# A change to a kernel

A Trainium2 kernel in raw Bass. Each change is traced through the code before it is run; then its result is given, and at the end why.

## The inputs

From the reference program:

~~~python
kernel_name = 'mk_macaron_d1_jaxref_r4_7463c1'
~~~

The reference program's inputs, by name, type and shape:

~~~text
L0_attn_x: float32 [4, 1024, 256]
L0_attn_Wq: float32 [256, 256]
L0_attn_bq: float32 [256]
L0_attn_Wk: float32 [256, 256]
L0_attn_bk: float32 [256]
L0_attn_Wv: float32 [256, 256]
L0_attn_bv: float32 [256]
L0_attn_Wo: float32 [256, 256]
L0_attn_bo: float32 [256]
L0_attn_J_attn: float32 [16, 16, 16]
L0_attn_lambda_attn: float32 []
L0_ffn_Wg: float32 [256, 8]
L0_ffn_W_in: float32 [8, 256, 1024]
L0_ffn_W_out: float32 [8, 512, 256]
~~~

## The kernel

This version passes the check below. Parts that the changes do not touch are left out, as marked.

~~~python
from contextlib import ExitStack
import concourse.bass as bass
from concourse import mybir
F32 = mybir.dt.float32
F32R = mybir.dt.float32r
BF16 = mybir.dt.bfloat16
I32 = mybir.dt.int32
ALU = mybir.AluOpType
ACT = mybir.ActivationFunctionType
AX = mybir.AxisListType
P = 128
BATCH, SEQ, D = 4, 1024, 256
TOK = BATCH * SEQ
NT = TOK // P
KD = D // P
# ... lines 16 to 29 left out
class Kit:
# ... lines 31 to 48 left out
    def sems_until(self, ctx, prefix, names):
        some = [ctx.enter_context(self.nc.semaphore(f"{prefix}_{n}")) for n in names.split()]
# ... lines 51 to 53 left out
        for sems in [*self.kept.values(), self.passing]:
# ... lines 55 to 58 left out
    def sems(self, prefix, names):
        return [self.sem(f"{prefix}_{n}") for n in names.split()]
def chain(kit, eng, sem):
    def link(ins):
        kit.steps[sem] = kit.steps.get(sem, 0) + 1
# ... lines 64 to 72 left out
    link.done = 0
# ... lines 74 to 76 left out
    kit.steps[sem] = kit.steps.get(sem, 0) + trips * steps
# ... lines 78 to 95 left out
HEADS, HD = 16, 16
GH = 4
NG = HEADS // GH
HP = 32
HV = HD + 1
PACK = 6 * HD
KT = SEQ // P
QC = 512
# ... lines 104 to 200 left out
        last = pe.matmul(out, mean[:, k, u * P:(u + 1) * P], wo[:, k, :], start=(k == 0), stop=(k == KD - 1))
# ... lines 202 to 204 left out
def route(kit, c, r, x_dram, wg_dram, w_in_dram, w_out_dram, xn_dram, sum_dram, held, tail=None):
    nc, x, wg = kit.nc, c["x"], c["wg"]
    CH, G = 2, NT // 4
    U = NT // CH
    PIECES = 4
# ... lines 210 to 212 left out
    with ExitStack() as ctx:
# ... lines 214 to 246 left out
        stats_done = kit.sem(f"r{r}_stats_done")
# ... lines 248 to 264 left out
        held.update(list_ready=list_ready, w_split=w_split, sums_out=sums_out)
# ... lines 266 to 272 left out
        def sync(sp):
# ... lines 274 to 288 left out
            sp.dma_start(sum_dram.rearrange("(t p) d -> p t d", p=P), x[:].rearrange("p (t d) -> p t d", d=D)).then_inc(sums_out, 16)
# ... lines 290 to 292 left out
        def gpsimd(pool):
# ... lines 294 to 296 left out
            if tail:
# ... lines 298 to 300 left out
                nc.gpsimd.affine_select(out=spreader[:], in_=spreader[:], compare_op=ALU.is_ge, fill=0.0,
                                        base=HD - 1, pattern=[[-1, P]], channel_multiplier=HD).then_inc(spreader_made, 1)
# ... lines 303 to 318 left out
            pool.wait_ge(rows_out, 16 * (NT // 4))
# ... lines 320 to 323 left out
        def vector(dve):
            link = chain(kit, dve, "dve_step")
            def variances(part):
                tiles = PARTS[part]
                variance_of(nc, link, c["stats"][:, tiles, :], [a[:, tiles] for a in tmp], root_ready)
            def deviations(part):
                tiles = PARTS[part]
                rstd_of(nc, link, c["stats"][:, tiles, :], rstd[:, tiles], shift[:, tiles], [a[:, tiles] for a in tmp],
                        root_done, part + 1).then_inc(deviated, 1)
            def normalize(g):
                for t in range(g * 4, g * 4 + 4):
                    nc.vector.tensor_scalar(xn[:, t * D:(t + 1) * D], x[:, t * D:(t + 1) * D], rstd[:, t:t + 1],
                                            shift[:, t:t + 1], ALU.mult, ALU.add).then_inc(normed, 1)
            def add_pair(v):
# ... lines 338 to 340 left out
                nc.vector.tensor_tensor(xt, y_at[v % NY], xt, ALU.add).then_inc(y_read, 1)
            def pair_stats(v):
                dve.wait_ge(y_read, v + 1)
                for t in range(IN_ATTENTION + 2 * v, IN_ATTENTION + 2 * v + 2):
                    tile_stats(nc, c, t).then_inc(stats_done, 1)
# ... lines 346 to 350 left out
            if tail:
# ... lines 352 to 366 left out
                dve.wait_ge(stats_done, 2 * PAIRS)
# ... lines 368 to 378 left out
                dve.wait_ge(stats_done, NT - IN_ATTENTION)
# ... lines 380 to 384 left out
            else:
                nc.vector.memset(lgT_ps[:], 0.0).then_inc(blank, 1)
                for part, tiles in enumerate(PARTS):
                    for t in range(NT)[tiles]:
                        if t % (NT // 4) == 0:
                            dve.wait_ge(c["x_in"][t // (NT // 4)], 16)
                        tile_stats(nc, c, t).then_inc(stats_done, 1)
                    dve.wait_ge(stats_done, tiles.stop)
# ... lines 393 to 463 left out
            def late_columns(z):
                kts = slice(z * N, (z + 1) * N)
                if z >= 2:
                    dve.wait_ge(lane_made, z)
                    dve.wait_ge(piece_read, PIECES + z - 1)
# ... lines 469 to 478 left out
            dve.wait_ge(piece_read, PIECES)
# ... lines 480 to 482 left out
            dve.wait_ge(piece_read, 2 * PIECES)
            tokens(slice(ST, SLOTS), late_ps[:, 0:LATE], late_ps[:, LATE:])
        def scalar(act):
            if r == 0:
                nc.scalar.dma_start(c["wg"][:], wg_dram.rearrange("(k p) e -> p k e", p=P)).then_inc(c["wg_in"], 16)
            def roots(part):
                tiles = PARTS[part]
                act.wait_ge(root_ready, part + 1)
                nc.scalar.activation(rstd[:, tiles], tmp[2][:, tiles], ACT.Sqrt, scale=1.0 / D).then_inc(root_done, 1)
# ... lines 492 to 561 left out
            for z in range(PIECES):
                act.wait_ge(is_made, z + 2)
                if z >= 2:
                    act.wait_ge(piece_read, PIECES + z - 1)
# ... lines 566 to 671 left out
def experts(kit, c, r, w_in_dram, w_out_dram, xn_dram, sum_dram, held):
    nc = kit.nc
    with ExitStack() as ctx:
# ... lines 675 to 715 left out
        def gpsimd(pool):
            last_row = nc.gpsimd.to_reg(TOK - 1)
            def send(e, ci):
                c0, n = CHUNKS[ci]
                for j in range(c0 // P, (c0 + n) // P):
# ... lines 721 to 723 left out
                    nc.gpsimd.indirect_dma_start(sum_dram, bass.IndirectOffsetOnAxis(ap=sum_row[:, at:at + 1], axis=0), res[j][:], None,
                                                 bounds_check=last_row, oob_is_err=False, compute_op=ALU.add).then_inc(added, 16)
# ... lines 726 to 745 left out
        def vector(dve):
            dve.sem_inc(o_done, O0)
            link = chain(kit, dve, "dve_step")
            def rows_and_choices():
# ... lines 750 to 752 left out
                link(nc.vector.tensor_scalar(second, numbers[:], float((NUMBER0 + NT) * P), None, ALU.is_ge))
                link(nc.vector.tensor_scalar(first, second, -1.0, 1.0, ALU.mult, ALU.add))
                nc.vector.tensor_tensor(sum_row[:], none[:], held["token"][:], ALU.add).then_inc(list_ready, 1)
# ... lines 756 to 760 left out
            def body(i, u, more, first=False):
# ... lines 762 to 783 left out
                def gates():
# ... lines 785 to 788 left out
                    nc.vector.tensor_tensor(both[:], of[:, :, D], of[:, :, D + 1], ALU.add).then_inc(gate_parts, 1)
# ... lines 790 to 795 left out
                    nc.vector.tensor_tensor(by_choice[0][:], by_choice[0][:], by_choice[1][:], ALU.add).then_inc(gate_parts, 1)
# ... lines 797 to 887 left out
        def tensor(pe):
            pe.sem_inc(s_lo_done, 1)
            pe.sem_inc(res_ready, RES0)
            def transposes(e, u, tile, ci, chunks=CHUNKS, sems=SLOTS_IN):
                c0, n = chunks[ci]
                pe.wait_ge(slots_in[u][sems[ci]], (tile + 1) * 16 * (n // P))
# ... lines 894 to 899 left out
            def body(i, u, more, first=False):
                e = i * 2 + u
                chunks = FIRST_CHUNKS if first else CHUNKS
                def up(ci, between={}):
# ... lines 904 to 907 left out
                    for f in range(KF):
# ... lines 909 to 911 left out
                        for half, bank, done in ((0, a_ps, a_done), (KF, g_ps, g_done)):
# ... lines 913 to 918 left out
                            last.then_inc(done, 1)
# ... lines 920 to 957 left out
FIRST_LATER = SEQ // QC
ALL_HALVES = BATCH * SEQ // QC
def projections(kit, ctx, w):
    sb = lambda n, s, dt=F32: kit.sb(f"q_{n}", s, dt, ctx)
    with ExitStack() as over:
        some = lambda n, s: kit.sb(f"q_{n}", s, F32R, over)
        weights = {"hi": some("w_hi", [P, PROJ_W + KD * P]), "lo": some("w_lo", [P, PROJ_W + KD * P]),
                   "tq_hi": some("tq_hi", [P, QC]), "tq_lo": some("tq_lo", [P, QC])}
    means = [sb(f"mean_of{i}", [P, KD, QC]) for i in range(4)]
    sb("rest", [P, QC])
    proj = {"w": w, "loads": 3 + 2 * KD + 2 + 1, **weights, "means": means,
            "bias": sb("bias", [P, 3, KD]), "shift": sb("shift", [P, NT]), "rstd": sb("rstd", [P, NT]),
# ... lines 970 to 976 stand in the diff
def jt(a, g):
    return a[:, PROJ_W + g * P:PROJ_W + (g + 1) * P]
Q_HI, T_HI, Q_LO, T_LO, K_HI, TK_HI, K_LO, TK_LO = range(8)
HALF, OUTS = GH * HD, 2 * 16
# ... lines 981 to 994 stand in the diff
    w, loaded = proj["w"], proj["in"]
    for m, name in enumerate(("WqT", "WkT", "WvT")):
        eng.dma_start(proj["raw"][:, m * KD * D:(m + 1) * KD * D].rearrange("p (k e) -> p k e", k=KD),
                      w[name].rearrange("(k p) e -> p k e", p=P)).then_inc(loaded, 16)
    for m, name in enumerate(("bq", "bk")):
        for k in range(KD):
            eng.dma_start(proj["bias"][:, m, k:k + 1], w[name][k * P:(k + 1) * P].rearrange("(p o) -> p o", o=1)).then_inc(loaded, 16)
    eng.dma_start(proj["bv"][:], w["bv"].partition_broadcast(P)).then_inc(loaded, 16)
    eng.dma_start(proj["lam"][:], w["lam"].partition_broadcast(P)).then_inc(loaded, 16)
    eng.dma_start(proj["raw"][:, PROJ_W:].rearrange("p (g e) -> p g e", g=KD),
                  w["J"].rearrange("g p e -> p g e")).then_inc(loaded, 16)
def load_group(eng, group, packs, v_dram, gi, sem):
    qp, kp, vg = group
    rows = packs.rearrange("n a (r j) c -> n (a r) (j c)", j=GH)[bass.ds(gi, 1), :, :]
    for t, to, at, n in ((qp, 0, 0, 4 * HD), (qp, 4 * HD, 0, 2 * HD), (kp, 0, 4 * HD, 2 * HD), (kp, 2 * HD, 4 * HD, 4 * HD)):
        eng.dma_start(t[to:to + n, :, :].rearrange("p j c -> p (j c)").bitcast(F32),
                      rows[:, at:at + n, :].rearrange("o p c -> (o p) c")).then_inc(sem, 16)
    eng.dma_start(vg[:].rearrange("p t h c -> p (t h c)"), v_dram[gi, :, :, :].rearrange("p t c -> p (t c)")).then_inc(sem, 16)
GROUP_LOADS = 5
def group_tiles(kit, ctx, u):
    return (kit.sb(f"a_qp{u}", [PACK + 1, GH, SEQ], F32R, ctx), kit.sb(f"a_kp{u}", [PACK + 1, GH, SEQ], F32R, ctx),
            kit.sb(f"a_vg{u}", [P, KT, GH, HV], F32, ctx))
def project(kit, c, passing, proj, sum_dram, packs, v_dram, group, group_in):
    nc, x = kit.nc, c["x"]
    U = QC // P
    with ExitStack() as ctx:
        sb = lambda n, s, dt=F32: kit.sb(f"q_{n}", s, dt, ctx)
        ps = lambda n, s: kit.ps(f"q_{n}", s, ctx)
        shift, rstd, vals, raw = proj["shift"], proj["rstd"], proj["vals"], proj["raw"]
        tmp = [sb(f"tmp{i}", [P, NT]) for i in range(4)]
        w_hi, w_lo, bias, bv, lam = (proj[n] for n in ("hi", "lo", "bias", "bv", "lam"))
        stage = [sb(f"stage{u}", [P, D]) for u in range(U)]
        x_hi, x_lo = ([sb(f"{n}{u}", [P, KD, QC], F32R) for u in range(2)] for n in ("x_hi", "x_lo"))
        full = {n: [sb(f"{n}{u}", [P, QC]) for u in range(KD)] for n in ("q", "tq", "t", "k", "tk")}
        tq_hi, tq_lo = ([proj[n], sb(f"{n}1", [P, QC], F32R)] for n in ("tq_hi", "tq_lo"))
        pack = [sb(f"pack{u}", [P, 8, QC], F32R) for u in range(KD)]
        tp = ps("tp", [P, KD, QC])
        y_ps = [ps(f"y{u}", [P, QC]) for u in range(2)]
        t_ps = [ps(f"t{u}", [P, QC]) for u in range(KD)]
        v_ps = [ps(f"v{u}", [P, QC]) for u in range(2)]
        (stats_done, v_ready, root_ready, root_done, normed, tposed, x_hi_done, x_lo_done,
         y_done, full_done, hi_done, lo_done, tq_rest, t_done, t_read, v_done, v_read, v_out, pool_lo) = kit.sems_until(
            passing, "q", "stats_done v_ready root_ready root_done normed tposed x_hi_done x_lo_done "
            "y_done full_done hi_done lo_done tq_rest t_done t_read v_done v_read v_out pool_lo")
        q_out, k_out = kit.sems_until(passing, "q_q_out", "0 1"), kit.sems_until(passing, "q_k_out", "0 1")
# ... lines 1040 to 1066 stand in the diff
                pool.wait_ge(v_ready, 1)
                nc.gpsimd.memset(vals[:, :, :, :, HD:HD + 1], 1.0).then_inc(v_ready, 1)
                pool.wait_ge(v_ready, 2)
                nc.gpsimd.memset(group[1][PACK:PACK + 1, :, :].bitcast(F32), 1.0).then_inc(v_ready, 1)
                pool.wait_ge(v_ready, 3)
                for i in HALVES:
                    for g in range(KD):
                        for n, (name, hi, lo) in enumerate((("q", Q_HI, Q_LO), ("k", K_HI, K_LO), ("tk", TK_HI, TK_LO))):
                            pool.wait_ge(hi_done, i * 10 + g * 5 + (1, 3, 4)[n])
                            nc.gpsimd.tensor_tensor(pack[g][:, lo, :], full[name][g][:], pack[g][:, hi, :].bitcast(F32),
                                                    ALU.subtract).then_inc(pool_lo, 1)
# ... lines 1078 to 1094 stand in the diff
                    dve.wait_ge(tposed, i + 1)
                    for u in range(U):
                        t = i * U + u
                        nc.vector.tensor_scalar(stage[u][:], x[:, bass.ds(t * D, D)],
                                                rstd[:, bass.ds(t, 1)], shift[:, bass.ds(t, 1)],
                                                ALU.mult, ALU.add).then_inc(normed, 1)
                def x_rest(i, half):
                    dve.wait_ge(x_hi_done, i + 1)
                    nc.vector.tensor_tensor(x_lo[half][:], tp[:], x_hi[half][:].bitcast(F32), ALU.subtract).then_inc(x_lo_done, 1)
                def splits(i, g):
                    for n, (name, to) in enumerate((("q", pack[g][:, Q_HI, :]), ("tq", tq_hi[g][:]),
                                                    ("k", pack[g][:, K_HI, :]), ("tk", pack[g][:, TK_HI, :]))):
                        dve.wait_ge(full_done, 8 + i * 8 + g * 4 + n + 1)
                        if name in "qk":
                            kit.part(dve)
                            dve.wait_ge((q_out if name == "q" else k_out)[g], OUTS + i * OUTS)
# ... lines 1111 to 1115 left out
                def tangents(i, g):
                    dve.wait_ge(t_done, i * 2 + g + 1)
                    dve.wait_ge(lo_done, i * 2 + 2)
                    nc.vector.tensor_scalar(full["t"][g][:], t_ps[g][:], lam[:, 0:1], None, ALU.mult).then_inc(t_read, 1)
                    dve.wait_ge(t_read, i * 2 + g + 1 + 2)
                    nc.vector.tensor_copy(pack[g][:, T_HI, :], full["t"][g][:]).then_inc(hi_done, 1)
                    dve.wait_ge(hi_done, i * 10 + g * 5 + 5)
                    nc.vector.tensor_tensor(pack[g][:, T_LO, :], full["t"][g][:], pack[g][:, T_HI, :].bitcast(F32),
                                            ALU.subtract).then_inc(lo_done, 1)
                def body():
                    for half in range(2):
                        i = half
# ... lines 1128 to 1167 stand in the diff
                    nc.scalar.copy(x_hi[half][:], tp[:]).then_inc(x_hi_done, 1)
                def body():
                    for half in range(2):
                        i = half
                        for g in range(KD):
                            if g == 1 and i + 1 < FIRST_LATER:
                                x_high(i + 1, 1 - half)
                            for m in range(2):
# ... lines 1176 to 1181 stand in the diff
                                    nc.scalar.activation(full["q"][g][:], y_ps[n % 2][:], ACT.Identity, bias=bias[:, 2, g:g + 1],
                                                         scale=0.25).then_inc(full_done, 1)
                                else:
                                    nc.scalar.activation(full["k"][g][:], y_ps[n % 2][:], ACT.Identity,
# ... lines 1186 to 1200 stand in the diff
                    for z, (a, b) in enumerate(terms):
                        last = nc.tensor.matmul(out, a, b, start=(z == 0), stop=(z == len(terms) - 1))
                    last.then_inc(last_sem, 1)
                def transposes(i):
                    pe.wait_ge(x_lo_done, i + 1)
                    for u in range(U):
                        pe.wait_ge(normed, i * U + u + 1)
                        for k in range(KD):
# ... lines 1209 to 1218 left out
                def tangents(i, g):
                    pe.wait_ge(tq_rest, 2 + i * 2 + g + 1)
                    pe.wait_ge(t_read, i * 2 + 2)
                    split_product(t_ps[g][:], [(jt(w_hi, g), tq_hi[g][:]), (jt(w_hi, g), tq_lo[g][:]),
                                               (jt(w_lo, g), tq_hi[g][:])], t_done)
                def values(i, half, u):
                    pe.wait_ge(v_read, i * U + u + 1)
                    split_product(v_ps[u % 2][:, 0:D], [(a[half][:, k, u * P:(u + 1) * P], wt(b, 2, k, 0, D)) for k in range(KD)
                                                        for a, b in ((x_hi, w_hi), (x_lo, w_hi), (x_hi, w_lo))], v_done)
                def body():
                    for half in range(2):
                        i = half
                        go_on = i + 1 < FIRST_LATER
                        first_products(i, half)
                        if go_on:
                            transposes(i + 1)
# ... lines 1235 to 1248 stand in the diff
    late = lambda n: [kit.sb(f"p_{n}{z}", [P, KD, QC], F32, ctx) for z in range(2)]
    return {"wo": kit.sb("p_wo", [P, KD, D], F32, ctx), "mean": late("mean"), "inv": late("inv"),
            "mean_third": late("mean_third"), "inv_third": late("inv_third"), "pad": kit.sb("p_pad", [P, 2 * P // 8], F32, ctx)}
def attend(kit, c, proj, sum_dram, packs, v_dram, o_dram, inv_dram, wo_dram, bo_dram, group, group_in):
    nc, x = kit.nc, c["x"]
    GROUPS = BATCH * NG
    NB = 3
    def diagonal(k0):
# ... lines 1257 to 1265 left out
    with ExitStack() as ctx:
# ... lines 1267 to 1273 left out
        wts = [sb(f"wts{u}", [P, GH, 2 * QC]) for u in range(2)]
# ... lines 1275 to 1278 left out
        w_hi, w_lo, bias, bv, lam, vals, tq_hi, tq_lo = (proj[n] for n in ("hi", "lo", "bias", "bv", "lam", "vals", "tq_hi", "tq_lo"))
        with ExitStack() as over:
            x_hi, x_lo = (kit.sb(f"a_{n}", [P, KD, QC], F32R, over) for n in ("x_hi", "x_lo"))
        means = proj["means"] + tail["mean_third"]
        invs = [sb(f"inv{z}", [P, KD, QC]) for z in range(2)] * 2 + tail["inv_third"]
        held_sums = vals[:].rearrange("p g u h c -> p (g u h c)")
        bo, sums, divisors = bv, held_sums[0:EARLY, 0:QC], held_sums[:, QC:QC + PER_LANE]
        room = x[:].rearrange("p (a c) -> p a c", c=QC)
        pack = room[:, 0:8, :].bitcast(F32R)
# ... lines 1288 to 1293 left out
        (made, bo_in, scored, weighed, cleared, mixed, maxed, max_read, topped, turned, negated, o_taken,
         bo_added, sums_in, inverted, inv_out) = kit.sems(
            "a", "made bo_in scored weighed cleared mixed maxed max_read topped turned negated o_taken bo_added sums_in inverted inv_out")
        (normed, tposed, x_hi_done, x_rest, y_done, full_done, xh_in, high, low, t_done, t_full, v_done, v_read, v_out, q_out, k_out, blank) = kit.sems(
            "b", "normed tposed x_hi_done x_rest y_done full_done xh_in high low t_done t_full v_done v_read v_out q_out k_out blank")
        x_back = kit.sems("b_x_back", "0 1 2 3")
        wo_in, averaged, out_done, out_read, stats_done = kit.sems("c", "wo_in averaged out_done out_read stats_done")
        mean_in, tail_in = kit.sems("c_mean_in", "0 1 2 3") * 2, kit.sems("c_tail_in", "0 1")
        loaded = [group_in] + kit.sems("a_loaded", "1 2")
        row_in = kit.sems("a_row_in", "0 1 2 3")
        stored = kit.sems("a_stored", "0 1")
# ... lines 1305 to 1308 left out
        SHARE = [2] * (NS * GH)
        Q, PER_GROUP, LEAD, LAG = NS * GH, GH * NU, NU, 4
# ... lines 1311 to 1322 left out
        LATER = range(FIRST_LATER, ALL_HALVES)
# ... lines 1324 to 1326 left out
        BO_FROM, BO_TILES = HOSTS + 1, NT // (GROUPS - HOSTS - 2) // 2
# ... lines 1328 to 1331 left out
        def half_in(g):
            return FIRST_LATER + 1 + g // 2
# ... lines 1334 to 1338 left out
        def first_events():
            some = []
            for at, event in enumerate(EVENTS[:after_units[PER_GROUP + LEAD]]):
                some += [what[:1] + (FIRST_LATER,) + what[1:] for what in IN_FIRST.get(at, ())]
# ... lines 1343 to 1357 left out
        def nth(i, g=0):
            return (i - FIRST_LATER) * KD + g
        def groups(body):
            for g in range(GROUPS):
                body(g, g % NB)
        with nc.Block() as block:
            @block.sync
            def _(sp):
                def next_groups(g, u):
                    sp.wait_ge(mixed, MIX0 + (g + 1) * NS)
                    load_group(nc.sync, tiles[u], packs, v_dram, g + NB, loaded[u])
                for ch in range(2):
                    sp.sem_inc(stored[ch], OUT0)
                def packs_out(i, g):
                    sp.wait_ge(low, nth(i, g) * 5 + 4)
                    send_pack(sp, packs, pack, i, g, slice(K_HI, 8), k_out)
                    sp.wait_ge(low, nth(i, g) * 5 + 5)
                    send_pack(sp, packs, pack, i, g, slice(0, K_HI), q_out)
                def values_out(i):
                    sp.wait_ge(v_read, (i + 1 - FIRST_LATER) * U_HALF)
                    send_values(sp, v_dram, vals, i, v_out)
                def next_half(i):
                    sp.wait_ge(tposed, nth(i))
                    load_half(sp, xh, sum_dram, i, xh_in)
                def all_out(i):
                    sp.wait_ge(q_out, nth(i + 1) * OUTS)
                    sp.wait_ge(k_out, nth(i + 1) * OUTS)
                    sp.wait_ge(v_out, (i + 1 - FIRST_LATER) * NG * 16)
                for out, n in proj["outs"]:
                    sp.wait_ge(out, n)
                load_group(nc.sync, tiles[0], packs, v_dram, 0, loaded[0])
                next_half(FIRST_LATER + 1)
                packs_out(FIRST_LATER, 0)
                load_group(nc.sync, tiles[1], packs, v_dram, 1, loaded[1])
                values_out(FIRST_LATER)
                load_group(nc.sync, tiles[2], packs, v_dram, 2, loaded[2])
                packs_out(FIRST_LATER, 1)
# ... lines 1395 to 1406 left out
                for q in range(4):
                    rows = slice(q * TOK // 4, (q + 1) * TOK // 4)
                    sp.dma_start(x[:, q * NT // 4 * D:(q + 1) * NT // 4 * D].rearrange("p (t d) -> p t d", d=D),
                                 sum_dram[rows, :].rearrange("(t p) d -> p t d", p=P)).then_inc(x_back[q], 16)
# ... lines 1411 to 1419 left out
                for g in range(HOSTS, GROUPS - NG - 1):
# ... lines 1421 to 1423 left out
                all_stored(GROUPS - NG)
                sp.dma_start(sums, of_heads(o_dram)[0:EARLY // 2, HD, :, :]).then_inc(sums_in, 16)
                next_groups(GROUPS - NG - 1, (GROUPS - NG - 1) % NB)
# ... lines 1427 to 1433 left out
                next_groups(GROUPS - NG, (GROUPS - NG) % NB)
# ... lines 1435 to 1443 left out
                third = (BATCH - 1) * HEADS
# ... lines 1445 to 1455 left out
            def _(pool):
# ... lines 1457 to 1460 left out
                def split(i, g, some):
# ... lines 1462 to 1466 left out
                def queries(i, g):
                    if nth(i, g):
                        pool.wait_ge(q_out, nth(i, g) * OUTS)
                    pool.wait_ge(full_done, nth(i, g) * 4 + 2)
                    split(i, g, ((0, full[1], tq_hi[:], tq_lo[:]), (1, full[0], pack[:, Q_HI, :], pack[:, Q_LO, :])))
                def keys(i, g):
# ... lines 1473 to 1475 left out
                    split(i, g, ((2, full[2], pack[:, K_HI, :], pack[:, K_LO, :]), (3, full[3], pack[:, TK_HI, :], pack[:, TK_LO, :])))
                def tangents(i, g):
                    pool.wait_ge(t_full, nth(i, g) + 1)
                    split(i, g, ((4, full[1], pack[:, T_HI, :], pack[:, T_LO, :]),))
# ... lines 1480 to 1484 left out
                def add_bo(g, n):
                    t0 = ((g - BO_FROM) * 2 + n) * BO_TILES
                    if g == BO_FROM and n == 0:
                        pool.wait_ge(bo_in, 16)
                    pool.wait_ge(x_back[t0 // (NT // 4)], 16)
                    nc.gpsimd.tensor_tensor(xv[:, t0:t0 + BO_TILES, :], xv[:, t0:t0 + BO_TILES, :],
                                            bo[:].unsqueeze(1).to_broadcast([P, BO_TILES, D]), ALU.add).then_inc(bo_added, 1)
# ... lines 1492 to 1500 left out
                pool.wait_ge(low, nth(FIRST_LATER + 1) * 5)
# ... lines 1502 to 1504 left out
                def body(g, u):
                    for s in range(NS):
                        for z, (kt, col, q0, w, lead) in enumerate(on_diagonal(s)):
                            if z == 0:
                                pool.wait_ge(weighed, 2 + g * NS * GH + (s + 1) * GH)
                                kit.part(pool)
                            block_w = wts[(u * NS + s) % 2][:, :, col:col + P]
                            nc.gpsimd.affine_select(out=block_w, in_=block_w, compare_op=ALU.is_ge, fill=0.0, base=0,
                                                    pattern=[[0, GH], [1, P]], channel_multiplier=-1).then_inc(cleared, 1)
# ... lines 1514 to 1527 left out
            def _(dve):
                dve.wait_ge(made, 1)
                dve.sem_inc(turned, 2)
                def norm(i):
                    if nth(i):
                        dve.wait_ge(xh_in, (i - FIRST_LATER) * 16)
                    for u in range(U_HALF):
                        t = i * U_HALF + u
                        here = xh[:, u * D:(u + 1) * D]
                        nc.vector.tensor_scalar(here, here if nth(i) else x[:, t * D:(t + 1) * D], proj["rstd"][:, t:t + 1],
                                                proj["shift"][:, t:t + 1], ALU.mult, ALU.add).then_inc(normed, 1)
                def rest_of_x(i, k, at):
                    dve.wait_ge(x_hi_done, nth(i, k) + 1)
                    nc.vector.tensor_tensor(x_lo[:, k, :], m_ps[at][:], x_hi[:, k, :].bitcast(F32), ALU.subtract).then_inc(x_rest, 1)
                def add_bias(i, u, at):
                    if nth(i):
                        dve.wait_ge(v_out, (i - FIRST_LATER) * NG * 16)
                    else:
                        dve.wait_ge(*proj["outs"][-1])
                    dve.wait_ge(v_done, (i - FIRST_LATER) * U_HALF + u + 1)
                    nc.vector.tensor_tensor(vals[:, :, u, :, 0:HD], m_ps[at][:, 0:D].rearrange("p (g h c) -> p g h c", h=GH, c=HD),
                                            bv[:].rearrange("p (g h c) -> p g h c", h=GH, c=HD), ALU.add).then_inc(v_read, 1)
                def seen(n, h, z, at):
# ... lines 1551 to 1555 left out
                    if (qt + 1) * P == part * QC + width:
                        kit.part(dve)
                        nc.vector.tensor_tensor_reduce(products, products, c["mask"][:, QC - width:], 1.0, MASKED,
                                                       ALU.add, ALU.max, top).then_inc(max_read, 1)
                    else:
                        nc.vector.reduce_max(top, products, AX.X).then_inc(max_read, 1)
                    if z == NU - 1:
                        dve.wait_ge(max_read, m + 1)
                        dve.wait_ge(turned, n * GH + h + 1)
                        nc.vector.reduce_max(tops[h % 2][:], parts[h % 2][:], AX.X).then_inc(topped, 1)
                        dve.wait_ge(topped, n * GH + h + 1)
                def add_out(t, at):
# ... lines 1568 to 1574 left out
                    nc.vector.tensor_tensor(xt, m_ps[at][:, 0:D], xt, ALU.add).then_inc(out_read, 1)
                    dve.wait_ge(out_read, t + 1)
                    tile_stats(nc, c, t).then_inc(stats_done, 1)
# ... lines 1578 to 1608 left out
                dve.wait_ge(stats_done, IN_ATTENTION)
            @block.scalar
            def _(act):
                act.sem_inc(mixed, 2)
                def negate(n, h):
                    act.wait_ge(turned, n * GH + h + 1 + 2)
# ... lines 1615 to 1619 left out
                def row(n, h):
                    act.wait_ge(negated, n * GH + h + 1)
# ... lines 1622 to 1639 left out
                def tangents(i, g, at):
                    act.wait_ge(t_done, nth(i, g) + 1)
                    act.wait_ge(low, nth(i, g) * 5 + 2)
                    nc.scalar.activation(full[1], m_ps[at][:], ACT.Copy, scale=lam[:, 0:1]).then_inc(t_full, 1)
                def high_of_x(i, k, at):
                    if nth(i):
                        act.wait_ge(y_done, nth(i) * 2)
                        act.wait_ge(v_done, (i - FIRST_LATER) * U_HALF)
# ... lines 1648 to 1657 left out
                def body(g, u):
                    for s in range(NS):
                        for j in range(GH):
                            q = s * GH + j
                            act.wait_ge(scored, g * NS * GH + q + 1)
# ... lines 1663 to 1687 left out
            def _(pe):
                pe.sem_inc(weighed, 2)
                pe.sem_inc(o_taken, 1)
                def free_bank(event):
# ... lines 1692 to 1695 left out
                    if what == "turn":
                        pe.wait_ge(negated, last[0] * GH + last[1] + 1)
                    elif what == "max":
                        pe.wait_ge(max_read, last[0] * PER_GROUP + last[1] * NU + last[2] + 1)
                    elif what == "x":
                        pe.wait_ge(x_rest, nth(*last[1:]) + 1)
# ... lines 1702 to 1707 left out
                    else:
                        pe.wait_ge(v_read, (last[1] - FIRST_LATER) * U_HALF + last[2] + 1)
# ... lines 1710 to 1713 left out
                def turn_x(i, k, at):
                    pe.wait_ge(normed, (i - FIRST_LATER + 1) * U_HALF)
# ... lines 1716 to 1718 left out
                def queries_or_keys(i, g, m, at):
                    if (g, m) == (0, 0):
                        pe.wait_ge(x_rest, nth(i + 1))
                    split_product(m_ps[at][:], [(wt(a, m, k, g * P, P), b[:, k, :]) for k in range(KD)
                                                for a, b in ((w_hi, x_hi), (w_hi, x_lo), (w_lo, x_hi))]).then_inc(y_done, 1)
                def tangents(i, g, at):
                    pe.wait_ge(low, nth(i, g) * 5 + 1)
                    split_product(m_ps[at][:], [(jt(w_hi, g), tq_hi[:]), (jt(w_hi, g), tq_lo[:]), (jt(w_lo, g), tq_hi[:])]).then_inc(t_done, 1)
                def values(i, u, at):
                    split_product(m_ps[at][:, 0:D], [(a[:, k, u * P:(u + 1) * P], wt(b, 2, k, 0, D)) for k in range(KD)
                                                     for a, b in ((x_hi, w_hi), (x_lo, w_hi), (x_hi, w_lo))]).then_inc(v_done, 1)
# ... lines 1730 to 1747 left out
                def turn(n, h):
                    pe.wait_ge(topped, n * GH + h + 1)
# ... lines 1750 to 1759 left out
                def score(g, u, s, j):
# ... lines 1761 to 1764 left out
                    pe.wait_ge(weighed, g * NS * GH + q + 1)
# ... lines 1766 to 1770 left out
                def mix(g, u, s, blocks, done):
                    ch = STEPS[s][0]
                    for kt, col, q0, w, lead in blocks:
# ... lines 1774 to 1777 left out
                        for j in range(GH):
                            pe.wait_ge(weighed, 2 + g * NS * GH + s * GH + j + 1)
# ... lines 1780 to 1807 left out
def program(nc, x, w, out):
    with ExitStack() as ctx:
        kit = Kit(nc, ctx)
        c = constants(kit)
        scratch = lambda name, shape: nc.dram_tensor(name, shape, F32, kind="Internal").ap()
        xn_dram = scratch("normalized", (TOK, ROW))
        sum_dram = scratch("sums", (TOK, D))
        packs = scratch("packs", (BATCH * NG, 8, GH * HD, SEQ))
        v_dram = scratch("values", (BATCH * NG, P, KT, GH * HV))
# ... lines 1817 to 1844 left out
        with ExitStack() as first:
            for name, width in (("rank_i", EXP), ("spots_i", P), ("lane_i", 1)):
                c[name] = kit.sb(name, [P, width], I32, first)
            c["x_in"] = kit.sems("const_x_in", "0 1 2 3")
            c["wg_in"], c["made"] = kit.sems("const", "wg_in made")
            mixture(0, sum_dram)
        with ExitStack() as passing:
            with ExitStack() as attention:
                group = group_tiles(kit, attention, 0)
                group_in = kit.sem("a_loaded_0")
                proj = projections(kit, attention, w)
# ... lines 1856 to 1861 left out
def kernel(**inputs):
# ... lines 1863 to 1866 left out
    arrays = {"x": a("L0_attn_x").reshape(TOK, D), "Wg": a("L0_ffn_Wg"), "W_in": a("L0_ffn_W_in"), "W_out": a("L0_ffn_W_out"),
# ... lines 1868 to 1879 left out
    arrays = {n: np.ascontiguousarray(v) for n, v in arrays.items()}
# ... lines 1881 to 1886 left out
~~~

## The check

Each version is built for the chip and then run in the instruction-level simulator with its race detector on. The run must end, and the outputs must be finite and agree with the reference within bounds. A version can fail by a data race, a semaphore race, a deadlock, NaN or inf, wrong values, a read of memory that it has not written, or a refusal by the build. The simulator fills memory that was never written with NaN and refuses most reads of bytes that still belong to an earlier tile.

## Change 1, to the kernel above

~~~diff
--- before.py
+++ after.py
@@ -970,7 +970,7 @@
             "vals": sb("vals", [P, NG, U_HALF, GH, HV]),
             "bv": sb("bv", [P, D]), "lam": sb("lam", [P, 1])}
     proj["in"], proj["split"] = kit.sems("q", "w_in w_split")
-    proj["x_in"] = kit.sems("q_x_in", "0 1 2 3")
+    proj["x_in"] = kit.sems("q_x_in", "0 1 2 3 4")
     return proj
 def wt(a, m, k, e0, n):
     return a[:, (m * KD + k) * D + e0:(m * KD + k) * D + e0 + n]
@@ -981,14 +981,14 @@
 def load_half(eng, xh, sum_dram, i, sem):
     eng.dma_start(xh.rearrange("p (t d) -> p t d", d=D),
                   sum_dram[i * QC:(i + 1) * QC, :].rearrange("(t p) d -> p t d", p=P)).then_inc(sem, 16)
-def send_pack(eng, packs, pack, i, g, arrays, out):
+def send_pack(eng, packs, pack, i, g, arrays, out, sides=(0, 1)):
     b, half = divmod(i, SEQ // QC)
-    for z in range(2):
+    for z in sides:
         eng.dma_start(packs[b * NG + 2 * g + z, :, :, half * QC:(half + 1) * QC].rearrange("a p c -> p a c")[:, arrays, :],
                       pack[z * HALF:(z + 1) * HALF, arrays, :].bitcast(F32)).then_inc(out, 16)
-def send_values(eng, v_dram, vals, i, out):
+def send_values(eng, v_dram, vals, i, out, groups=range(NG)):
     b, half = divmod(i, SEQ // QC)
-    for g in range(NG):
+    for g in groups:
         eng.dma_start(v_dram[b * NG + g, :, half * U_HALF:(half + 1) * U_HALF, :].rearrange("p t c -> p (t c)"),
                       vals[:, g, :, :, :].rearrange("p u h c -> p (u h c)")).then_inc(out, 16)
 def load_projections(eng, proj):
@@ -1040,27 +1040,34 @@
         proj["outs"] = [(out, OUTS + FIRST_LATER * OUTS) for out in q_out + k_out] + [(v_out, 16 + FIRST_LATER * NG * 16)]
         BT = NT // BATCH
         HALVES = range(FIRST_LATER)
+        PIECES = [(0, U), (U, BT)] + [(b * BT, (b + 1) * BT) for b in range(1, BATCH)]
         with nc.Block() as block:
             @block.sync
             def _(sp):
                 rows = lambda a: a.rearrange("p (t d) -> p t d", d=D)
-                def reload(b):
-                    sp.dma_start(rows(x[:])[:, b * BT:(b + 1) * BT, :],
-                                 sum_dram[b * SEQ:(b + 1) * SEQ, :].rearrange("(t p) d -> p t d", p=P)).then_inc(proj["x_in"][b], 16)
+                def reload(z):
+                    t0, t1 = PIECES[z]
+                    sp.dma_start(rows(x[:])[:, t0:t1, :],
+                                 sum_dram[t0 * P:t1 * P, :].rearrange("(t p) d -> p t d", p=P)).then_inc(proj["x_in"][z], 16)
                 reload(0)
                 load_projections(sp, proj)
-                for b in range(1, BATCH):
-                    reload(b)
+                for z in range(1, len(PIECES)):
+                    reload(z)
                 for sem, n in ((pool_lo, 6), (tq_rest, 2), (lo_done, 2), (t_read, 2), (full_done, 8), (v_out, 16)) + tuple((out, OUTS) for out in q_out + k_out):
                     sp.sem_inc(sem, n)
                 for i in HALVES:
                     for g in range(KD):
                         sp.wait_ge(pool_lo, 6 + (i + 1) * 6 - (3 if g == 0 else 0))
                         send_pack(sp, packs, pack[g], i, g, slice(K_HI, 8), k_out[g])
+                        last = (i, g) == (FIRST_LATER - 1, KD - 1)
+                        if last:
+                            sp.wait_ge(v_read, (i + 1) * U + 2)
+                            send_values(sp, v_dram, vals, i, v_out, range(NG // 2))
                         sp.wait_ge(lo_done, 2 + (i + 1) * 2 - (1 if g == 0 else 0))
-                        send_pack(sp, packs, pack[g], i, g, slice(0, K_HI), q_out[g])
-                    sp.wait_ge(v_read, (i + 1) * U + 2)
-                    send_values(sp, v_dram, vals, i, v_out)
+                        send_pack(sp, packs, pack[g], i, g, slice(0, K_HI), q_out[g], (0,) if last else (0, 1))
+                    if not last:
+                        sp.wait_ge(v_read, (i + 1) * U + 2)
+                        send_values(sp, v_dram, vals, i, v_out)
             @block.gpsimd
             def _(pool):
                 nc.gpsimd.memset(vals[:], 0.0).then_inc(v_ready, 1)
@@ -1078,17 +1085,16 @@
             @block.vector
             def _(dve):
                 link = chain(kit, dve, "dve_step")
-                tiles_of = lambda b0, b1: slice(b0 * BT, b1 * BT)
-                def statistics(b):
-                    dve.wait_ge(proj["x_in"][b], 16)
-                    for t in range(b * BT, (b + 1) * BT):
+                def statistics(z):
+                    dve.wait_ge(proj["x_in"][z], 16)
+                    for t in range(*PIECES[z]):
                         tile_stats(nc, c, t).then_inc(stats_done, 1)
-                def variances(b0, b1):
-                    ts = tiles_of(b0, b1)
-                    dve.wait_ge(stats_done, b1 * BT)
+                def variances(t0, t1):
+                    ts = slice(t0, t1)
+                    dve.wait_ge(stats_done, t1)
                     variance_of(nc, link, c["stats"][:, ts, :], [a[:, ts] for a in tmp], root_ready)
-                def deviations(b0, b1, done):
-                    ts = tiles_of(b0, b1)
+                def deviations(t0, t1, done):
+                    ts = slice(t0, t1)
                     link(rstd_of(nc, link, c["stats"][:, ts, :], rstd[:, ts], shift[:, ts], [a[:, ts] for a in tmp], root_done, done))
                 dve.sem_inc(tposed, 1)
                 def norm(i):
@@ -1128,40 +1134,46 @@
                         go_on = i + 1 < FIRST_LATER
                         if go_on:
                             norm(i + 1)
-                            statistics(1)
+                            statistics(2)
                         splits(i, 0)
                         tangents(i, 0)
                         if not go_on:
-                            variances(1, BATCH)
+                            variances(BT, NT)
                         if go_on:
                             x_rest(i + 1, 1 - half)
                         splits(i, 1)
+                        if not go_on:
+                            add_values(i)
+                            deviations(BT, NT, 3)
                         tangents(i, 1)
                         if go_on:
-                            statistics(2)
-                        dve.wait_ge(v_out, 16 + i * NG * 16)
-                        for u in range(U):
-                            dve.wait_ge(v_done, i * U + u + 1)
-                            nc.vector.tensor_tensor(vals[:, :, u, :, 0:HD], v_ps[u % 2][:, 0:D].rearrange("p (g h c) -> p g h c", h=GH, c=HD),
-                                                    bv[:].rearrange("p (g h c) -> p g h c", h=GH, c=HD), ALU.add).then_inc(v_read, 1)
-                        if go_on:
                             statistics(3)
+                            add_values(i)
+                            statistics(4)
+                def add_values(i):
+                    dve.wait_ge(v_out, 16 + i * NG * 16)
+                    for u in range(U):
+                        dve.wait_ge(v_done, i * U + u + 1)
+                        nc.vector.tensor_tensor(vals[:, :, u, :, 0:HD], v_ps[u % 2][:, 0:D].rearrange("p (g h c) -> p g h c", h=GH, c=HD),
+                                                bv[:].rearrange("p (g h c) -> p g h c", h=GH, c=HD), ALU.add).then_inc(v_read, 1)
                 statistics(0)
-                variances(0, 1)
-                deviations(0, 1, 1)
+                variances(0, U)
+                deviations(0, U, 1)
                 norm(0)
                 dve.wait_ge(proj["split"], 1)
                 nc.vector.tensor_tensor(proj["lo"][:], raw[:], proj["hi"][:].bitcast(F32), ALU.subtract).then_inc(proj["split"], 1)
+                x_rest(0, 0)
                 nc.vector.tensor_scalar(proj["bias"][:, 2, :], proj["bias"][:, 0, :], 0.25, None, ALU.mult).then_inc(proj["split"], 1)
-                x_rest(0, 0)
+                statistics(1)
+                variances(U, BT)
+                deviations(U, BT, 2)
                 dve.wait_ge(v_ready, 2)
                 body()
-                deviations(1, BATCH, 2)
             @block.scalar
             def _(act):
-                def roots(b0, b1, done):
+                def roots(t0, t1, done):
                     act.wait_ge(root_ready, done)
-                    ts = slice(b0 * BT, b1 * BT)
+                    ts = slice(t0, t1)
                     nc.scalar.activation(rstd[:, ts], tmp[2][:, ts], ACT.Sqrt, scale=1.0 / D).then_inc(root_done, 1)
                 def x_high(i, half):
                     act.wait_ge(tposed, i + 2)
@@ -1176,6 +1188,8 @@
                                 n = g * 2 + m
                                 names = (("q", "tq"), ("k", "tk"))[m]
                                 act.wait_ge(y_done, i * 4 + n + 1)
+                                if (g, m) == (0, 0):
+                                    act.wait_ge(proj["split"], 3)
                                 act.wait_ge(pool_lo, i * 6 + 6)
                                 act.wait_ge(tq_rest, i * 2 + 2)
                                 if m == 0:
@@ -1186,15 +1200,22 @@
                                                          bias=bias[:, 1, g:g + 1]).then_inc(full_done, 1)
                                 nc.scalar.activation(full[names[1]][g][:], y_ps[n % 2][:], ACT.Tanh,
                                                      bias=bias[:, m, g:g + 1]).then_inc(full_done, 1)
-                roots(0, 1, 1)
+                def last_out(i):
+                    act.wait_ge(v_read, (i + 1) * U + 2)
+                    send_values(act, v_dram, vals, i, v_out, range(NG // 2, NG))
+                    act.wait_ge(pool_lo, 6 + (i + 1) * 6 - 2)
+                    act.wait_ge(lo_done, 2 + (i + 1) * 2)
+                    send_pack(act, packs, pack[1], i, 1, slice(0, K_HI), q_out[1], (1,))
+                roots(0, U, 1)
                 act.wait_ge(proj["in"], proj["loads"] * 16)
                 nc.scalar.copy(proj["hi"][:], raw[:]).then_inc(proj["split"], 1)
                 x_high(0, 0)
+                roots(U, BT, 2)
                 body()
-                roots(1, BATCH, 2)
+                roots(BT, NT, 3)
+                last_out(FIRST_LATER - 1)
             @block.tensor
             def _(pe):
-                pe.wait_ge(proj["split"], 3)
                 pe.sem_inc(x_lo_done, 1)
                 pe.sem_inc(v_read, 2)
                 def split_product(out, terms, last_sem):
@@ -1235,14 +1256,18 @@
                         q_or_k(i, half, 1, 0)
                         tangents(i, 0)
                         q_or_k(i, half, 1, 1)
-                        tangents(i, 1)
+                        if go_on:
+                            tangents(i, 1)
                         for u in range(U):
                             values(i, half, u)
+                        if not go_on:
+                            tangents(i, 1)
                 def first_products(i, half):
                     pe.wait_ge(x_lo_done, i + 2)
                     q_or_k(i, half, 0, 0)
                     q_or_k(i, half, 0, 1)
                 transposes(0)
+                pe.wait_ge(proj["split"], 2)
                 body()
 EARLY = (BATCH - 1) * HEADS * 2
 def last_tiles(kit, ctx):
~~~

### Trace

**Step 1. The diff, in order.**
- `projections`: `proj["x_in"]` grows from four to five semaphores.
- `send_pack`, `send_values`: new arguments `sides` and `groups`; the defaults keep all DMAs.
- Sync: x is reloaded in five `PIECES`. In the last half, values go out earlier (groups 0, 1) and only side 0 of the last q pack goes.
- Vector: `statistics`, `variances`, `deviations` take pieces or tile bounds. `add_values` becomes a function, and in the last half it and `deviations(BT, NT, 3)` come before `tangents(i, 1)`. The bias op moves behind `x_rest(0, 0)`.
- Scalar: three `roots`; a wait `split >= 3`; `last_out` with three DMAs.
- Tensor: the wait `split >= 3` at the start becomes `split >= 2` after `transposes(0)`. In the last half `values` comes before `tangents(i, 1)`.

**Step 2. Pieces.** NT = 32, BT = 8, U = 4, FIRST_LATER = 2. `PIECES` = (0,4), (4,8), (8,16), (16,24), (24,32). These cover every tile once, and `t0 * P:t1 * P` gives the matching 512 or 1024 rows. There are five pieces and five semaphores, each reaching 16 from one DMA. `statistics(0)` and `(1)` run before the body; `(2)`, `(3)`, `(4)` run in trip 0. `stats_done` stands at 4, 8, 16, 24, 32.
The waits are `t1` = 4, 8 and 32, each after the statistics it counts.

**Step 3. Is `rstd` ready for each `norm`?** `norm(0)` reads tiles 0 to 3 after `deviations(0, U, 1)`. `norm(1)` reads 4 to 7 at the start of trip 0, after `deviations(U, BT, 2)`. Both sets end in a `link(...)`, whose body is left out; `norm(0)` already depended on that form. `root_ready` is raised once per variances call, giving 1, 2, 3, and `roots` waits on 1, 2, 3 in that order. The column slices of `rstd` and `tmp` are disjoint, so `roots(U, BT, 2)` writing columns 4 to 7 does not meet `norm(0)`.

**Step 4. Startup: can the engines wait in a circle?** DVE: norm(0), wait split 1, lo (split 2), `x_rest(0, 0)` waiting for `x_hi_done >= 1`, bias (split 3), statistics(1), variances, deviations waiting for root_done 2. ACT: roots 1, weight copy (split 1), `x_high(0, 0)` waiting for `tposed >= 2`, roots 2. PE: `transposes(0)` needs x_lo_done 1 (its own increment) and normed 1 to 4, then raises tposed from 1 to 2.
With the old wait at PE's start this would close a circle, bias behind x_rest behind the transposes. The removed line opens it: PE does not need split before the transposes.

**Step 5. What did the removed PE wait cover?** The weights: `split >= 2` means ACT's hi copy and DVE's lo. DVE is strict FIFO, so the bias increment cannot come before lo's, and lo itself waits for 1. Hence 2 is met by exactly those two. `body()` on PE, with all `wt` and `jt` reads, stands after it.
The bias column 2: its reader is ACT's `bias[:, 2, g:g + 1]`, now behind `act.wait_ge(proj["split"], 3)` at (g, m) = (0, 0), before the first activation of that trip. Columns 0 and 1 come from DMAs covered by the wait on `proj["in"]`. The transposes read `stage`, guarded by `normed`.
`x_high(0, 0)` may now overlap DVE's lo op reading `raw`. ACT writes `x_hi` and DVE reads `raw` and `hi`. Where `raw` is placed is not printed; `x_hi` is allocated in `project` after `proj` exists, so no printed line makes them share bytes.

**Step 6. `tp` and x_lo.** ACT reads `tp` after tposed; DVE reads it after x_hi_done 1, so ACT and DVE are ordered on those banks. `transposes(1)` rewrites `tp` after `x_lo_done >= 2`, which is the initial 1 plus `x_rest(0, 0)`. `norm(1)` reuses `stage` after `tposed >= 2`.

**Step 7. Last half on PE and DVE, i = 1.** PE issues values u = 0 to 3 with waits `v_read >= 5, 6, 7, 8`. v_read is 2 + 4 = 6 after trip 0, so u = 0, 1 go, and u = 2 needs the first add. DVE reaches `add_values(1)` after `splits(1, 1)`, which needs `full_done` from ACT and the g = 1 products, issued before the values. `v_out >= 80` is 16 plus the four i = 0 DMAs, sent by SP at the end of its first trip. v_done waits are 5 to 8.
Then `deviations(BT, NT, 3)` waits for root_done 3. ACT gives it after its body, which needs y_done, `pool_lo >= 12` and `tq_rest >= 4`, none from `tangents(1, 1)`. PE's `tangents(1, 1)` needs `tq_rest >= 6` (2 + 4 splits) and `t_read >= 4` (2 + 2). DVE then takes t_done 4. No circle arises.

**Step 8. Trip 0.** PE keeps tangents(0, 1), then values. DVE keeps tangents(0, 1), statistics(3), add_values(0), statistics(4). `add_values` is defined below `body` but before the call `body()`, so the closure resolves. It uses only `i` and `u`.

**Step 9. ACT's new sends.** `act.wait_ge(v_read, 10)` is 2 + 8, all adds of both halves. The ones column was fenced by DVE's `v_ready >= 2` before its adds. For the pack: slice 0:4 is Q_HI, T_HI, Q_LO, T_LO. Pool's count after the q subtraction at i = 1, g = 1 is 6 + 6 + 3 + 1 = 16, and the wait is 6 + 12 - 2 = 16. Is T_LO in? `lo_done >= 6` is 2 + 4, the last `tangents`, which itself waited for hi_done 20. Q_HI is therefore covered too. DMA from ACT is HWDGE and a plain copy is legal there.
`last_out` stands after `roots(BT, NT, 3)`, so DVE's wait for root_done 3 is satisfied before ACT waits for lo_done 6.

**Step 10. SP's last trip.** At (1, 1): pool_lo 18, k pack; v_read 10, groups 0 and 1; lo_done 6, side 0 of q. v_read does not depend on any later SP line. The `if not last` tail uses the value left by g = 1, false at i = 0, so all four groups go out there; at i = 1 it is skipped.

**Step 11. Shared semaphores.** v_out: 16 + 64 + 32 (SP) + 32 (ACT) = 144, matching `16 + FIRST_LATER * NG * 16`. q_out[1]: 32 + 32 + 16 + 16 = 96 = `OUTS + FIRST_LATER * OUTS`. Could a wait be met by a mix of these? The earlier waits are `v_out >= 80` and `q_out[1] >= 64`, and both precede, through v_read and lo_done, the DMAs of i = 1. The later waits take the full sums. The Trainium skill, on DMA bandwidth and descriptors, says only the full count means that data landed; here it is the full count of every DMA. `attend` waits on `proj["outs"]` before `load_group`, so it covers ACT's stores too.

**Step 12. Space.** No tile is added. One semaphore more is taken; the total in use cannot be formed from the printed lines.

**Step 13. Weighing.** No fault was found. The riskiest new access is ACT's send of `pack[1]` and `vals` with semaphores shared with SP, closed by `act.wait_ge(v_read, 10)` for `vals`, by `act.wait_ge(lo_done, 2 + (i + 1) * 2)` together with pool_lo 16 for `pack[1]`, and by the unchanged totals in `proj["outs"]`. Left over are the semaphore total and the placement of `raw`. The forecast is that the version will pass.

Verdict before the run: it passes the check (chance of passing: 84 in 100).

### Result

The version passed the check.

## Why change 1 passed

A near version failed with a data race:

~~~text
RaceCondition: Single-core race (core 0)
READ(q_pack1) without proper synchronization with prior op WRITE(q_pack1) which is Pool instruction #208, but this READ is only synchronized with Pool instructions through #204. The current op is SDMA packets on HWDGE queue of Activation (qActDynamicHW) engines 0,1,2,3,4,5,6,7,8,9,10,11,12,13,14,15 (#3 on engine 0).
Prior Instruction I-4907 :  PL TensorTensor wait:S[q_hi_done]>=16 out=[dt.float32r@q_pack1_set+1024:[[4096, 128], [1, 512]]] in=[dt.float32@q_q1_set:[[512, 128], [1, 512]], dt.float32@q_pack1_set:[[4096, 128], [1, 512]]] op=AluOpType.subtract  update:S[q_pool_lo]++1
[cut]
~~~

From that version to this one:

~~~diff
--- before.py
+++ after.py
@@ -1204,4 +1204,5 @@
                     act.wait_ge(v_read, (i + 1) * U + 2)
                     send_values(act, v_dram, vals, i, v_out, range(NG // 2, NG))
+                    act.wait_ge(pool_lo, 6 + (i + 1) * 6 - 2)
                     act.wait_ge(lo_done, 2 + (i + 1) * 2)
                     send_pack(act, packs, pack[1], i, 1, slice(0, K_HI), q_out[1], (1,))
~~~

The easiest place to break is `last_out`, where ACT rather than SP now sends side 1 of the last q pack. `slice(0, K_HI)` covers Q_HI, T_HI, Q_LO and T_LO. DVE writes three of these; Pool writes Q_LO.

`act.wait_ge(lo_done, 2 + (i + 1) * 2)` waits for 6, which is DVE's last T_LO and, through its `hi_done` wait of 20, DVE's high parts too. It says nothing of Pool's last write of Q_LO. SP had passed `pool_lo` 18 before its own send, but that wait orders nothing on ACT.

The near version lacks `act.wait_ge(pool_lo, 6 + (i + 1) * 6 - 2)`. Its message names Pool #208, waiting for `q_hi_done` 16 (10 + 5 + 1) and writing `q_pack1` at offset 1024, which is 2 × 512, array Q_LO. The reader is a DMA on Activation's queue. ACT was ordered only through #204. That fits its body wait of `pool_lo` 12, the end of half 0, with three g = 0 subtractions between. The added wait is for 16 = 6 + 6 + 3 + 1, met exactly by the increment of #208. The rule comes from the code's waits and the message.

The trace in hindsight. The forecast was right. Step 9 decided it: it asked which engine writes each of the four arrays, and closed Q_LO with `pool_lo` 16 and T_LO with `lo_done` 6. Recounted: the `values` waits are 5 to 8, `v_out` ends at 144, `q_out[1]` at 96, and the removed `split >= 3` wait would have closed a circle as step 4 says. Steps 3, 5 and 12 leaned on lines left out (`link`, `variance_of`, where `raw` lies, the semaphore total). The pass settles those doubts for the build and the simulator only; a run on a chip is not run.

To carry over. When a DMA send moves to another engine's queue, list every engine that writes the bytes sent and check that the new issuing engine's own waits cover each, directly or through another engine's waits; the old issuer's earlier waits do not by themselves carry over.
